# A change to a kernel

A Trainium2 kernel in raw Bass. Each change is traced through the code before it is run; then its result is given, and at the end why.

## The inputs

The reference program's inputs, by name, type and shape:

~~~text
x: float32 [2, 2048, 512]
ctx_1024: float32 [2, 77, 512]
mask_SxS_ik1: int32 [2048, 2048]
mask_BxS2_ik0: int32 [2, 77]
L0_xattn_q_w: float32 [512, 512]
L0_xattn_q_b: float32 [512]
L0_xattn_k_w: float32 [512, 512]
L0_xattn_k_b: float32 [512]
L0_xattn_v_w: float32 [512, 512]
L0_xattn_v_b: float32 [512]
L0_xattn_o_w: float32 [512, 512]
L0_xattn_o_b: float32 [512]
L0_xattn_cq_w: float32 [512, 512]
L0_xattn_cq_b: float32 [512]
L0_xattn_ck_w: float32 [512, 512]
L0_xattn_ck_b: float32 [512]
L0_xattn_cv_w: float32 [512, 512]
L0_xattn_cv_b: float32 [512]
L0_xattn_co_w: float32 [512, 512]
L0_xattn_co_b: float32 [512]
L0_xattn_lin1_w: float32 [512, 2048]
L0_xattn_lin1_b: float32 [2048]
L0_xattn_lin2_w: float32 [2048, 512]
L0_xattn_lin2_b: float32 [512]
L0_xattn_ln1_g: float32 [512]
L0_xattn_ln1_b: float32 [512]
L0_xattn_ln2_g: float32 [512]
L0_xattn_ln2_b: float32 [512]
L0_xattn_ln3_g: float32 [512]
L0_xattn_ln3_b: float32 [512]
L1_xattn_Wq: float32 [512, 1024]
L1_xattn_bq: float32 [1024]
L1_xattn_Wk: float32 [512, 1024]
L1_xattn_bk: float32 [1024]
L1_xattn_Wv: float32 [512, 1024]
L1_xattn_bv: float32 [1024]
L1_xattn_Wo: float32 [1024, 512]
L1_xattn_bo: float32 [512]
L1_xattn_gamma: float32 [512]
L1_xattn_beta: float32 [512]
~~~

## The kernel

This version passes the check below. Parts that the changes do not touch are left out, as marked.

~~~python
from contextlib import ExitStack
import concourse.bass as bass
from concourse import mybir
F32 = mybir.dt.float32
F32R = mybir.dt.float32r
BF16 = mybir.dt.bfloat16
I32 = mybir.dt.int32
ALU = mybir.AluOpType
ACT = mybir.ActivationFunctionType
AX = mybir.AxisListType
P = 128
B, S, D = 2, 2048, 512
TOK = B * S
# ... lines 14 to 21 left out
KEYS = 512
class Count:
    def __init__(self, sem, step=1, ahead=0):
        self.sem, self.step, self.ahead, self.start = sem, step, ahead, step * ahead
    def done(self, n):
        return n * self.step + self.step * (self.ahead + 1)
# ... lines 28 to 56 left out
def product(pe, out, w, x, first, last):
    pe.matmul(out, w[1], x[0], start=first, stop=False)
# ... lines 59 to 78 left out
    def count(self, name, step=1, ahead=0):
        return Count(self.sem(name), step, ahead)
# ... lines 81 to 84 left out
def tokens_of(m, first, tiles):
    return m[bass.ds(first, tiles * P), :].rearrange("(t p) n -> p t n", p=P)
# ... lines 87 to 125 left out
    st = Stage(nc, ctx, "const")
# ... lines 127 to 139 left out
class Tail:
    def __init__(self, st, tiles, residual, out, bias, gain, shift, minus_half, depth=2, bias_in_product=False):
        assert tiles % depth == 0
        self.depth, self.bias_in_product = depth, bias_in_product
        self.tiles, self.residual, self.out, self.half = tiles, residual, out, minus_half
        self.rows_dram = (bias, gain, shift)
        self.rows = [st.sb(f"row_{n}", [P, D]) for n in ("bias", "gain", "shift")]
# ... lines 147 to 165 left out
    def tile(self, rnd, t):
        return rnd * self.tiles + t, rnd * (self.tiles // self.depth) + t // self.depth, t % self.depth
# ... lines 168 to 170 left out
    def load(self, sp, rnd, t):
        n, k, s = self.tile(rnd, t)
        sp.wait_ge(self.var_done.sem, self.var_done.room(n, self.depth))
        sp.dma_start(self.res[s][:, :], self.residual[bass.ds(n * P, P), :]).then_inc(self.res_in[s].sem, 16)
    def start_dve(self, dve):
        dve.sem_inc(self.var_done.sem, self.var_done.start)
    def store(self, sp, rnd, t):
        n, k, s = self.tile(rnd, t)
        sp.wait_ge(self.finished.sem, self.finished.done(n))
        sp.dma_start(self.out[bass.ds(n * P, P), :], self.y[s][:, :]).then_inc(self.stored[s].sem, 16)
    def run_sync(self, sp, rounds, load_x, parts=1, lead=0):
        def round_of(rnd, left):
            for t in range(self.tiles):
                if t % (self.tiles // parts) == 0:
                    p = t * parts // self.tiles + 1 + lead
                    if left is None or p < left * parts:
                        load_x(rnd * parts + p, p % parts)
                if left != 1 or t + self.depth < self.tiles:
# ... lines 189 to 203 left out
        for c in self.stored:
            sp.wait_ge(c.sem, c.done(rounds * (self.tiles // self.depth) - 1))
# ... lines 206 to 246 left out
def project(nc, psum, ident, x, mask, weights, biases, halves, v_dram, bias_dram, open_max):
# ... lines 248 to 250 left out
    ROUNDS = B * BR
    MT = S // P // ROUNDS
    with ExitStack() as ctx:
        st = Stage(nc, ctx, "project")
# ... lines 255 to 265 left out
        mb = [st.sb(f"bias{j}", [P, S], BF16) for j in range(MT)]
# ... lines 267 to 282 left out
        with nc.Block() as block:
            @block.sync
            def _(sp):
# ... lines 286 to 288 left out
                def load(r):
                    sp.wait_ge(banks.ready, banks.made_before(r, f"xt{KC - 1}"))
                    sp.dma_start(xn[:, :, :], tokens_of(x, r * CH, T)).then_inc(x_in.sem, 16)
                    for m in range(MT):
                        sp.wait_ge(bias_made.sem, bias_made.room(r * MT + m, MT))
                        sp.dma_start(mi[m][:, :], mask[bass.ds((r * MT + m) * P, P), :]).then_inc(mask_in[m].sem, 16)
                def store(r):
                    for m in range(MT):
                        sp.wait_ge(bias_made.sem, bias_made.done(r * MT + m))
                        sp.dma_start(bias_dram[bass.ds((r * MT + m) * P, P), :], mb[m][:, :]).then_inc(bias_out[m].sem, 16)
                    for m, n in enumerate("qk"):
                        for o in range(KC):
                            sp.wait_ge(banks.read_of(f"{n}{o}"), banks.drained(r, f"{n}{o}"))
                        for h in range(2):
                            dst = halves[m][h].rearrange("(c p) s -> p c s", p=P)[
                                :, bass.ds(r // BR * KC, KC), bass.ds(r % BR * CH, CH)]
# ... lines 305 to 350 left out
            def _(act):
                act.wait_ge(biases_in.sem, biases_in.done(2))
                def one(r):
# ... lines 354 to 357 left out
                    for m, n in enumerate("qk"):
                        act.wait_ge(halves_out[m].sem, halves_out[m].room(r, 1))
                        for o in range(KC):
                            act.wait_ge(banks.ready, banks.made(r, f"{n}{o}"))
                            act.activation(out[m][0][:, o, :], banks.bank(f"{n}{o}"), ACT.Identity,
                                                     bias=bcol[m][:, o:o + 1]).then_inc(out_hi.sem, 1)
                rounds(act, one)
            @block.vector
            def _(dve):
# ... lines 367 to 371 left out
                def one(r):
# ... lines 373 to 382 left out
                    for m, n in enumerate("qk"):
# ... lines 384 to 389 left out
                        if m < MT:
                            dve.wait_ge(bias_made.sem, bias_made.done(r * MT + m))
                            dve.tensor_reduce(
                                open_max[:, bass.ds(r * MT + m, 1), :].rearrange("p o k -> p (o k)"),
                                mb[m][:, :].rearrange("p (k s) -> p k s", s=KEYS), AX.X, ALU.max).then_inc(open_made.sem, 1)
                    dve.wait_ge(v_out.sem, v_out.room(r, 1))
                    for t in range(T):
                        dve.wait_ge(banks.ready, banks.made(r, f"v{t}"))
                        dve.tensor_tensor(
                            vo[:, t, :, 0:HD0], banks.bank(f"v{t}").rearrange("p (h d) -> p h d", d=HD0),
                            brow[:, :].rearrange("p (h d) -> p h d", d=HD0), ALU.add).then_inc(banks.read_of(f"v{t}"), 1)
                rounds(dve, one)
def choose_window(nc, psum, ones, open_max, choice):
    NB, NT = S // KEYS, S // P
    with ExitStack() as ctx:
        st = Stage(nc, ctx, "choose")
        is_open = st.sb("is_open", [P, NT * NB])
        rows = st.sb("rows", [P, NB])
        full, empty, which = st.sb("full", [P, NB]), st.sb("empty", [P, NB]), st.sb("which", [P, NB])
        votes, res = st.sb("votes", [P, NB]), st.sb("res", [P, 2])
        place = st.sb("place", [P, NB])
        yes = st.sb("yes", [P, 2])
        step, counted = st.sem("step"), st.sem("counted")
        with nc.Block() as block:
            @block.vector
            def _(dve):
                n = 0
                def link(ins):
                    nonlocal n
                    n += 1
                    ins.then_inc(step, 1)
                    dve.wait_ge(step, n)
                link(dve.tensor_scalar(is_open[:, :], open_max[:, :, :].rearrange("p t k -> p (t k)"), 0.0, None,
                                       ALU.is_equal))
                for k in range(NB):
                    link(dve.memset(place[:, k:k + 1], float(k)))
                dve.wait_ge(counted, 1)
                link(dve.tensor_reduce(rows[:, :], psum[:, 0, 0:NT * NB].rearrange("p (t k) -> p k t", k=NB),
                                       AX.X, ALU.add))
                link(dve.tensor_scalar(full[:, :], rows[:, :], float(S), None, ALU.is_equal))
                link(dve.tensor_scalar(empty[:, :], rows[:, :], 0.0, None, ALU.is_equal))
                link(dve.scalar_tensor_tensor(votes[:, :], full[:, :], float(NB), empty[:, :], ALU.mult, ALU.add))
                link(dve.tensor_reduce(res[:, 0:1], votes[:, :], AX.X, ALU.add))
                link(dve.tensor_scalar(yes[:, 0:1], res[:, 0:1], float(2 * NB - 1), None, ALU.is_equal))
                link(dve.tensor_tensor(which[:, :], full[:, :], place[:, :], ALU.mult))
                link(dve.tensor_reduce(res[:, 1:2], which[:, :], AX.X, ALU.add))
                link(dve.tensor_tensor(yes[:, 1:2], res[:, 1:2], yes[:, 0:1], ALU.mult))
                link(dve.tensor_copy(choice[:, :], yes[0:1, :]))
            @block.tensor
            def _(pe):
                pe.wait_ge(step, 1)
                pe.matmul(psum[:, 0, 0:NT * NB], ones[:, :], is_open[:, :], start=True, stop=True).then_inc(counted, 1)
def attend(nc, psum, ident, halves, v_dram, bias_dram, att_dram, sums_dram, blocks, first):
    NK = blocks * KEYS
    G = 4
    NT = S // P
    TG = G // blocks
    HU = 2 if blocks == 1 else 1
    KT = KEYS // P
    U = G * HU
    SETS = 2 if blocks == 1 else 1
    NS = HU * NT * blocks
    N = SETS * NS
    WS, HEADS = NS // U, SETS * HU
    ROUNDS = B * H0 // HEADS
    HV = HD0 + 1
    PLACES = 16 if blocks == 1 else 8
    QW = TG * P
    MV = 2 * HD0
    SCORE, EXP, TURN = (17, 12, 9) if blocks == 1 else (10, 6, 5)
    assert N % PLACES == 0 and N // G % 4 == 0 and N // U % 2 == 0
    SCALE = float(HD0) ** -0.5
    TOFS, OOFS = 4, 6
    with ExitStack() as ctx:
        st = Stage(nc, ctx, f"attend{blocks}")
        bias = st.sb("bias", [P, NT, NK], BF16)
        v = st.sb("v", [P, NK // P, B, H0 * HV])
        kst, qst = ([[st.sb(f"{n}{m}{u}", [P, width], F32R) for u in range(HU)] for m in range(SETS)]
                    for n, width in (("k", NK), ("q", S)))
        pr = st.sb("weights", [P, PLACES, KEYS])
        pt = [[st.sb(f"weights_t{s}{u}", [P, G, KEYS]) for u in range(HU)] for s in range(2)]
        mx = st.sb("max", [P, 4, G])
        gmx = st.sb("group_max", [P, 4])
# ... lines 473 to 479 stand in the diff
        masked = st.count("masked", ahead=4)
        group_max = st.count("group_max_done")
        shifted = st.count("shift_done")
        exped = st.count("exp_done")
        turned = st.count("transposed", ahead=PLACES)
        moved = st.count("transposed_moved", ahead=2)
        summed = st.count("summed", ahead=max(2 * G, N // U * G))
        ones_set = st.count("ones_set")
        v_here = [st.count(f"v_of_head{m}", HU) for m in range(SETS)]
        taken = st.count("sums_taken", ahead=2)
        stored = [st.count(f"stored{m}", 32 * HU, 1) for m in range(SETS)]
        def place(n):
            m, k = n // NS, n % NS
            return (m, k % U // G, k // U * G + k % G, 0) if blocks == 1 else (m, 0, k // G, k % G)
        with nc.Block() as block:
            @block.sync
            def _(sp):
                def load(i, m):
                    sp.wait_ge(scored.sem, scored.room(i * N + ((m + 1) * NS - 1), N))
                    for u in range(HU):
                        row = i * (HEADS * HD0) + (m * HU + u) * HD0
                        for part in range(4):
                            rows = slice(part * HD0, (part + 1) * HD0)
                            sp.dma_start(kst[m][u][rows, :].bitcast(F32), halves[1][part % 2][
                                bass.ds(row, HD0), bass.ds(first * KEYS, NK)]).then_inc(kq_in[m].sem, 16)
                            sp.dma_start(qst[m][u][rows, :].bitcast(F32), halves[0][part // 2][
                                bass.ds(row, HD0), :]).then_inc(kq_in[m].sem, 16)
                def store(i, m):
                    sp.wait_ge(taken.sem, taken.done(i * (N // U) + ((m + 1) * WS - 1)))
                    for u in range(HU):
                        head = i * HEADS + (m * HU + u)
                        sp.dma_start(att_dram[bass.ds(head * HD0, HD0), :],
# ... lines 512 to 523 stand in the diff
                    for m in range(SETS):
                        load(i + 1, m)
                        store(i, m)
                for m in range(SETS):
                    store(ROUNDS - 1, m)
                for m in range(SETS):
                    sp.wait_ge(stored[m].sem, stored[m].done(ROUNDS - 1))
            @block.tensor
            def _(pe):
# ... lines 533 to 539 stand in the diff
                        pe.wait_ge(kq_in[m].sem, kq_in[m].done(i))
                    pe.wait_ge(masked.sem, masked.room(i * N + n, 4))
                    pe.matmul(psum[:, n % 4, :], qst[m][u][:, qt * P:(qt + 1) * P],
                                        kst[m][u][:, kb * KEYS:(kb + 1) * KEYS], start=True, stop=True).then_inc(scored.sem, 1)
                def turn(i, n):
                    pe.wait_ge(exped.sem, exped.done(i * N + n))
                    pe.wait_ge(moved.sem, moved.room(i * N + n, 2))
                    for c in range(KT):
                        last = pe.transpose(psum[:, TOFS + n % 2, c * P:(c + 1) * P],
                                            pr[:, n % PLACES, c * P:(c + 1) * P], ident[:, :])
                    last.then_inc(turned.sem, 1)
                def weigh(i, n):
                    w, k, m = n // U, n % U, n // NS
                    if n % NS == 0:
                        pe.wait_ge(v_here[m].sem, v_here[m].done(i))
                    if k == 0:
                        pe.wait_ge(moved.sem, moved.done(i * N + n + (U - 1)))
                        pe.wait_ge(taken.sem, taken.room(i * (N // U) + w, 2))
                    if k % HU:
                        return
                    j = k // HU
                    tiles = 1 if blocks == 1 else KT
                    for c in range(tiles):
                        for u in range(HU):
                            last = pe.matmul(psum[u * MV:(u + 1) * MV, OOFS + w % 2, 0:QW],
                                             vh[m][u][:, j * tiles + c, :], pt[w % 2][u][:, j, c * P:c * P + QW],
                                             start=j == 0 and c == 0, stop=j == G - 1 and c == tiles - 1)
                    last.then_inc(summed.sem, 1)
                def one(i, more):
                    for n in range(N):
                        if n + SCORE < N or more:
                            score(i + (n + SCORE) // N, (n + SCORE) % N)
                        if n + TURN < N or more:
                            turn(i + (n + TURN) // N, (n + TURN) % N)
                        weigh(i, n)
                for n in range(SCORE):
                    score(0, n)
                for n in range(TURN):
                    turn(0, n)
                with pe.Fori(0, ROUNDS - 1) as i:
                    one(i, True)
                one(ROUNDS - 1, False)
            @block.scalar
            def _(act):
                act.sem_inc(moved.sem, moved.start)
                def exp(i, n):
                    j = n % G
                    act.wait_ge(shifted.sem, shifted.done(i * (N // G) + n // G))
                    bias_of = neg[:, n // G % 4, j:j + 1] if blocks == 1 else neg[:, n // G % 4, 0:1]
                    act.activation(pr[:, n % PLACES, :], pr[:, n % PLACES, :], ACT.Exp, bias=bias_of,
                                   scale=SCALE).then_inc(exped.sem, 1)
                def move(i, n):
                    j, w, u = n % G, n // U, n % U // G
                    act.wait_ge(turned.sem, turned.done(i * N + n))
                    act.wait_ge(summed.sem, summed.room(i * (N // U * G) + (w * G + (G - 1)), 2 * G))
                    res = psum[:, TOFS + n % 2, :]
                    if blocks == 1:
                        act.activation(pt[w % 2][u][:, :, j * P:(j + 1) * P], res.rearrange("p (c q) -> p c q", q=P),
                                       ACT.Copy).then_inc(moved.sem, 1)
                    else:
                        act.activation(pt[w % 2][u][:, j, :], res, ACT.Copy).then_inc(moved.sem, 1)
                def one(i, more):
                    for n in range(N):
                        if n + TURN < N or more:
                            move(i + (n + TURN) // N, (n + TURN) % N)
                        if n + EXP < N or more:
                            exp(i + (n + EXP) // N, (n + EXP) % N)
                for n in range(EXP):
                    exp(0, n)
                for n in range(TURN):
                    move(0, n)
                with act.Fori(0, ROUNDS - 1) as i:
                    one(i, True)
                one(ROUNDS - 1, False)
            @block.gpsimd
            def _(pool):
                for m in range(SETS):
                    pool.sem_inc(stored[m].sem, stored[m].start)
# ... lines 618 to 624 stand in the diff
                        pool.sem_inc(passed, 1)
                        for u in range(HU):
                            pool.tensor_copy(vh[m][u][:, :, 0:HD0], v[:, :, :, :].rearrange("p t b n -> p t (b n)")[
                                :, :, bass.ds(i * (HEADS * HV) + (m * HU + u) * HV, HD0)]).then_inc(v_here[m].sem, 1)
            @block.vector
# ... lines 630 to 636 stand in the diff
                    dve.wait_ge(turned.sem, turned.room(i * N + n, PLACES))
                    dve.sem_inc(passed, 1)
                    dve.tensor_tensor_reduce(
                        pr[:, n % PLACES, :], psum[:, n % 4, :], bias[:, qt, kb * KEYS:(kb + 1) * KEYS], 1.0,
                        -3.0e38, ALU.add, ALU.max, mx[:, n // G % 4, n % G:n % G + 1]).then_inc(masked.sem, 1)
                    if n % G == G - 1:
                        g, p = i * (N // G) + n // G, n // G % 4
                        dve.wait_ge(masked.sem, masked.done(i * N + n))
                        if blocks == 1:
                            dve.tensor_scalar(neg[:, p, :], mx[:, p, :], -SCALE, None, ALU.mult).then_inc(shifted.sem, 1)
                        else:
                            dve.tensor_reduce(gmx[:, p:p + 1], mx[:, p, :], AX.X, ALU.max).then_inc(group_max.sem, 1)
                            dve.wait_ge(group_max.sem, group_max.done(g))
                            dve.tensor_scalar(neg[:, p, 0:1], gmx[:, p:p + 1], -SCALE, None, ALU.mult).then_inc(shifted.sem, 1)
                def take(i, n):
                    w, m = n // U, n // NS
                    if w % WS == 0:
                        dve.wait_ge(stored[m].sem, stored[m].room(i, 1))
                    dve.wait_ge(summed.sem, summed.done(i * (N // U * G) + (w * G + (G - 1))))
                    dve.tensor_copy(ao[m][:, w % WS * QW:(w % WS + 1) * QW], psum[0:HU * MV, OOFS + w % 2, 0:QW]).then_inc(
                        taken.sem, 1)
                def one(i, more):
                    for n in range(N):
                        if n + SCORE < N or more:
                            mask(i + (n + SCORE) // N, (n + SCORE) % N)
# ... lines 662 to 668 stand in the diff
def invert_sums(nc, sums_dram, inverse_dram, weight_jobs):
    with ExitStack() as ctx:
        st = Stage(nc, ctx, "invert")
        rows = st.sb("sums", [P, B * H0 * S // P])
        moved, inverted = st.count("moved", 16), st.count("inverted")
        splitter = Splitter(st, weight_jobs)
        assert len(weight_jobs) <= splitter.SLOTS
        def flat(m):
            return m.rearrange("h (c q) -> (h c) q", q=B * H0 * S // P)
        with nc.Block() as block:
            @block.sync
            def _(sp):
                sp.dma_start(rows[:, :], flat(sums_dram)).then_inc(moved.sem, 16)
                splitter.sync(sp)
                sp.wait_ge(inverted.sem, inverted.done(0))
                sp.dma_start(flat(inverse_dram), rows[:, :]).then_inc(moved.sem, 16)
                sp.wait_ge(moved.sem, moved.done(1))
            @block.scalar
            def _(act):
                splitter.scalar(act)
            @block.vector
            def _(dve):
                dve.wait_ge(moved.sem, moved.done(0))
                dve.reciprocal(rows[:, :], rows[:, :]).then_inc(inverted.sem, 1)
                splitter.vector(dve)
def join(nc, psum, consts, att_dram, sums_dram, inverse_dram, x, out, weight, bias, gain, shift):
    ident, half = consts
    T = 4
    CH = T * P
    ROUNDS = TOK // CH
    HT = P // HD0
    with ExitStack() as ctx:
        st = Stage(nc, ctx, "join")
        w = st.halves("w", [P, KC, D])
        invert_sums(nc, sums_dram, inverse_dram, [(rows_of(weight)[:, j:j + 2, :], w[0][:, j:j + 2, :], w[1][:, j:j + 2, :])
                                     for j in range(0, KC, 2)])
        raw, inv = ([st.sb(f"{n}{u}", [P, KC, CH]) for u in range(2)] for n in ("att", "inverse"))
        quo = st.sb("quotient", [P, KC, CH])
        at = [st.halves(f"att_t{s}", [P, KC, CH]) for s in range(2)]
        tail = Tail(st, 2 * T, x, out, bias, gain, shift, half, depth=4, bias_in_product=True)
        one_row, bias_row = st.sb("one_row", [1, P], F32R), st.halves("bias_row", [1, D])
        bias_split, one_set = st.sem("bias_row_split"), st.sem("one_row_set")
        banks = st.banks(psum, [f"y{u}{t}" for u in range(2) for t in range(T)])
        a_in = [st.count(f"att_in{u}", 16 * (1 + HT)) for u in range(2)]
        divided = st.count("divided", ahead=2 * KC)
        at_hi = st.count("att_t_hi", ahead=KC)
        split = st.count("att_t_split", ahead=1)
        with nc.Block() as block:
            @block.sync
            def _(sp):
                RB = ROUNDS // B
                def load(r, u):
                    sp.wait_ge(divided.sem, divided.room(r * KC + (KC - 1), 2 * KC))
                    cols = bass.ds(r % RB * CH, CH)
                    sp.dma_start(raw[u][:, :, :], att_dram.rearrange("(c p) q -> p c q", p=P)[
                        :, bass.ds(r // RB * KC, KC), cols]).then_inc(a_in[u].sem, 16)
                    for h in range(HT):
                        sp.dma_start(inv[u][h * HD0:(h + 1) * HD0, :, :], inverse_dram.rearrange(
                            "(c h) q -> h c q", h=HT)[h, bass.ds(r // RB * KC, KC), cols].partition_broadcast(
                                HD0)).then_inc(a_in[u].sem, 16)
                tail.run_sync(sp, ROUNDS // 2, load, parts=2, lead=2)
            @block.tensor
            def _(pe):
                pe.sem_inc(banks.ready, len(banks.names))
                for sem in banks.read:
                    pe.sem_inc(sem, 1)
                pe.wait_ge(bias_split, 2)
                pe.wait_ge(one_set, 1)
                with pe.Fori(0, ROUNDS // 2) as k:
                    for u in range(2):
                        for t in range(T):
                            pe.wait_ge(banks.read_of(f"y{u}{t}"), banks.free(k, f"y{u}{t}"))
                            for n, h in enumerate(bias_row):
                                pe.matmul(banks.bank(f"y{u}{t}"), one_row[:, :], h[:, :], start=n == 0, stop=False)
                            for c in range(KC):
                                if t == 0:
                                    pe.wait_ge(split.sem, split.done(k * 2 * KC + (u * KC + c)))
                                last = product(pe, banks.bank(f"y{u}{t}"),
                                               [h[:, c, t * P:(t + 1) * P] for h in at[u]],
                                               [h[:, c, :] for h in w], False, c == KC - 1)
# ... lines 749 to 806 left out
def cross(nc, psum, consts, name, heads, hd, x, context, ctx_mask, wq, bq, wk, bk, wv, bv, wo, bo, gain, shift,
# ... lines 808 to 812 left out
    BR = ROUNDS // B
# ... lines 814 to 822 left out
    with ExitStack() as ctx:
        st = Stage(nc, ctx, name)
        w1, w2 = st.halves("wq", [P, KC, W]), st.halves("wo", [P, NG, D])
        bqc = st.sb("bq", [P, NG])
        kd = st.halves("k", [P, B * NG, HG * CTX])
        vc = st.sb("v", [CTX, B * heads, hd])
        mrow = st.sb("mask_row", [P, B, CTX])
# ... lines 830 to 849 left out
        fixed_in = st.count("bq_in", 16)
# ... lines 851 to 862 left out
        with nc.Block() as block:
            @block.sync
            def _(sp):
                sp.dma_start(bqc[:, :], bq.rearrange("(c p) -> p c", p=P), allow_slow_non_contiguous=True).then_inc(
                    fixed_in.sem, 16)
# ... lines 868 to 872 left out
            def _(pe):
# ... lines 874 to 893 left out
                def score(k):
                    b = (k - 1) // BR
                    for t, g in parts:
                        name = f"s{t}{g}"
                        pe.wait_ge(banks.read_of(name), banks.free(k, name))
                        for m in range(GB):
# ... lines 900 to 902 left out
                            last = product(pe, banks.bank(name)[:, m * HG * CTX:(m + 1) * HG * CTX],
                                           [h[:, o, t * P:(t + 1) * P] for h in qt],
                                           [h[:, bass.ds(b * NG + o, 1), :].rearrange("p o n -> p (o n)")
# ... lines 906 to 946 left out
            def _(act):
                act.wait_ge(fixed_in.sem, fixed_in.done(0))
                def one(k, q, attention, output):
# ... lines 950 to 965 left out
                    if q:
                        for o in range(NG):
                            act.wait_ge(banks.ready, banks.made(k, f"q{o}"))
                            act.activation(qt[0][:, o, :], banks.bank(f"q{o}")[:, 0:CH], ACT.Identity,
                                           bias=bqc[:, o:o + 1]).then_inc(q_hi.sem, 1)
# ... lines 971 to 981 left out
            def _(dve):
                tail.start_dve(dve)
                def shift_scores(k, n):
# ... lines 985 to 991 left out
                    if masked:
                        b = (k - 1) // BR
                        dve.tensor_tensor(part, res, mrow[:, bass.ds(b, 1), :].to_broadcast([P, HB, CTX]),
# ... lines 995 to 1003 left out
                def invert_sum(k, n):
                    t, g = parts[n]
                    m, hs = (k - 1) * NPART + n, slice(g * HB, (g + 1) * HB)
# ... lines 1007 to 1042 left out
            def _(pool):
                tail.start_pool(pool)
                def one(k, q, attention, output):
# ... lines 1046 to 1048 left out
                    if attention:
                        pool.wait_ge(banks.ready, banks.made_before(k, f"o{NG - 1}"))
                        pool.sem_inc(tail.passed, 1)
                        pool.tensor_copy(vb[:, :, :], vc[:, bass.ds((k - 1) // BR * heads, heads), :]).then_inc(
                            v_here.sem, 1)
                        for n, (t, g) in enumerate(parts):
                            hs = slice(g * HB, (g + 1) * HB)
# ... lines 1056 to 1065 left out
def cross_context(nc, psum, ident, name, heads, hd, context, ctx_mask, wk, bk, wv, bv, kd, vc, mrow,
# ... lines 1067 to 1070 left out
    with ExitStack() as ctx:
        st = Stage(nc, ctx, f"{name}_context")
# ... lines 1073 to 1075 left out
        cn = st.sb("c", [CTX, B, D])
        ct = st.sb("ct", [P, KC, B, CTX])
        mi = st.sb("mask", [P, B, CTX], I32)
# ... lines 1079 to 1085 left out
        with nc.Block() as block:
# ... lines 1087 to 1097 left out
            def _(pe):
                pe.wait_ge(loaded, 16 * len(loads))
                for b in range(B):
# ... lines 1101 to 1104 left out
                pe.wait_ge(read, B)
                for o in range(NG):
                    if o >= 2:
                        pe.wait_ge(built, (o - 1) * B * HG)
                    for c in range(KC):
                        last = pe.matmul(psum[:, 2 + o % 2, 0:B * CTX], wks[:, c, o * P:(o + 1) * P],
# ... lines 1111 to 1113 left out
                for b in range(B):
# ... lines 1115 to 1120 left out
            def _(act):
                act.wait_ge(zeroed, 2)
                act.wait_ge(loaded, 16 * len(loads))
                for o in range(NG):
                    act.wait_ge(made, B + o + 1)
                    for b in range(B):
                        for h in range(HG):
                            rows = slice(h * hd, (h + 1) * hd)
                            act.activation(kd[0][rows, b * NG + o, h * CTX:(h + 1) * CTX],
                                           psum[rows, 2 + o % 2, b * CTX:(b + 1) * CTX], ACT.Identity,
                                           bias=bkc[rows, o:o + 1]).then_inc(hi_done, 1)
                splitter.scalar(act)
            @block.vector
            def _(dve):
                dve.wait_ge(zeroed, 2)
                dve.wait_ge(loaded, 16 * len(loads))
                for b in range(B):
# ... lines 1138 to 1141 left out
                for o in range(NG):
                    dve.wait_ge(hi_done, (o + 1) * B * HG)
                    for b in range(B):
                        for h in range(HG):
                            rows = slice(h * hd, (h + 1) * hd)
# ... lines 1147 to 1152 left out
                k = B
                for b in range(B):
                    for g in range(VB):
                        dve.wait_ge(made, B + NG + b * VB + g + 1)
# ... lines 1157 to 1169 left out
def feed(nc, psum, consts, x, w1, b1, w2, b2, gain, shift, out):
# ... lines 1171 to 1176 left out
    with ExitStack() as ctx:
        st = Stage(nc, ctx, "feed")
# ... lines 1179 to 1197 left out
        with nc.Block() as block:
# ... lines 1199 to 1246 left out
            def _(act):
                act.wait_ge(b1_in.sem, b1_in.done(0))
                def one(k, x_t, layers):
                    if layers:
                        for o in range(NF):
                            act.wait_ge(banks.ready, banks.made(k, f"h{o}"))
                            act.wait_ge(h_split.sem, h_split.room((k - 1) * NF + o, NR))
                            act.activation(hf[:, o % NR, :], banks.bank(f"h{o}")[:, 0:CH], ACT.Relu,
                                           bias=b1c[:, o:o + 1]).then_inc(banks.read_of(f"h{o}"), 1)
# ... lines 1256 to 1298 left out
def build(nc, a, out):
    def scratch(name, shape, dt=F32):
        return nc.dram_tensor(name, shape, dt, kind="Internal").ap()
    halves = [scratch(f"{n}_halves", (2, B * D, S)) for n in "qk"]
    v_dram = scratch("v_ones", (TOK, H0 * (HD0 + 1)))
    bias_dram = scratch("mask_bias", (S, S), BF16)
    att_dram, sums_dram, inverse_dram = (scratch(n, (B * k, S)) for n, k in (
# ... lines 1306 to 1310 left out
    with ExitStack() as ctx:
# ... lines 1312 to 1314 left out
        with ExitStack() as inner:
            st = Stage(nc, inner, "window")
            open_max = st.sb("open_max", [P, S // P, S // KEYS])
            choice = st.sb("choice", [1, 2], I32)
            project(nc, psum, ident, x, a["mask_SxS_ik1"], [layer[f"{n}_w"] for n in "qkv"],
                    [layer[f"{n}_b"] for n in "qkv"], halves, v_dram, bias_dram, open_max)
            choose_window(nc, psum, ones, open_max, choice)
            one_block = nc.values_load(choice[:, 0:1], min_val=0, max_val=1)
            block = nc.values_load(choice[:, 1:2], min_val=0, max_val=S // KEYS - 1)
            with nc.If(one_block):
                attend(nc, psum, ident, halves, v_dram, bias_dram, att_dram, sums_dram, 1, block)
            with nc.Else():
                attend(nc, psum, ident, halves, v_dram, bias_dram, att_dram, sums_dram,
                       S // KEYS, 0)
# ... lines 1329 to 1337 left out
def kernel(**inputs):
# ... lines 1339 to 1346 left out
    out = nc.dram_tensor("out", (B, S, D), F32, kind="ExternalOutput").ap()
# ... lines 1348 to 1350 left out
~~~

## The check

Each version is built for the chip and then run in the instruction-level simulator with its race detector on. The run must end, and the outputs must be finite and agree with the reference within bounds. A version can fail by a data race, a semaphore race, a deadlock, NaN or inf, wrong values, a read of memory that it has not written, or a refusal by the build. The simulator fills memory that was never written with NaN and refuses most reads of bytes that still belong to an earlier tile.

## Change 1, to the kernel above

~~~diff
--- before.py
+++ after.py
@@ -473,7 +473,8 @@
         neg = st.sb("neg_max", [P, 4, G])
         vh = [[st.sb(f"v_of_head{m}{u}", [P, NK // P, MV]) for u in range(HU)] for m in range(SETS)]
         ao = [st.sb(f"out{m}", [HU * MV, S]) for m in range(SETS)]
-        fixed_in = st.count("bias_v_in", 16)
+        bias_in = [st.count(f"bias_in{m}", 16) for m in range(2)]
+        v_in = st.count("v_in", 16)
         passed = st.sem("waits_passed")
         kq_in = [st.count(f"kq_in{m}", 16 * 8 * HU) for m in range(SETS)]
         scored = st.count("scored", ahead=N)
@@ -512,12 +513,15 @@
                                      ao[m][u * MV:u * MV + HD0, :]).then_inc(stored[m].sem, 16)
                         sp.dma_start(sums_dram[bass.ds(head, 1), :],
                                      ao[m][u * MV + HD0:u * MV + HD0 + 1, :]).then_inc(stored[m].sem, 16)
+                def load_bias(m, tiles):
+                    sp.dma_start(bias[:, tiles, :], bias_dram.rearrange("(t p) s -> p t s", p=P)[
+                        :, tiles, bass.ds(first * KEYS, NK)]).then_inc(bias_in[m].sem, 16)
+                load_bias(0, slice(0, G))
                 load(0, 0)
-                sp.dma_start(bias[:, :, :], bias_dram[:, bass.ds(first * KEYS, NK)].rearrange(
-                    "(t p) s -> p t s", p=P)).then_inc(fixed_in.sem, 16)
+                load_bias(1, slice(G, NT))
                 for b in range(B):
                     sp.dma_start(v[:, :, b, :], v_dram[bass.ds(first * KEYS + b * S, NK), :].rearrange(
-                        "(t p) n -> p t n", p=P)).then_inc(fixed_in.sem, 16)
+                        "(t p) n -> p t n", p=P)).then_inc(v_in.sem, 16)
                 for m in range(1, SETS):
                     load(0, m)
                 with sp.Fori(0, ROUNDS - 1) as i:
@@ -533,7 +537,6 @@
                 pe.sem_inc(scored.sem, scored.start)
                 pe.sem_inc(turned.sem, turned.start)
                 pe.sem_inc(summed.sem, summed.start)
-                pe.wait_ge(fixed_in.sem, fixed_in.done(B))
                 def score(i, n):
                     m, u, qt, kb = place(n)
                     if n % NS == 0:
@@ -618,7 +621,7 @@
                     for u in range(HU):
                         pool.memset(vh[m][u][:, :, HD0:], 1.0).then_inc(ones_set.sem, 1)
                 pool.wait_ge(ones_set.sem, ones_set.done(HEADS - 1))
-                pool.wait_ge(fixed_in.sem, fixed_in.done(B))
+                pool.wait_ge(v_in.sem, v_in.done(B - 1))
                 with pool.Fori(0, ROUNDS) as i:
                     for m in range(SETS):
                         pool.wait_ge(summed.sem, summed.room(i * (N // U * G) + ((m + 1) * WS * G - 1), N // U * G))
@@ -630,7 +633,7 @@
             def _(dve):
                 dve.sem_inc(masked.sem, masked.start)
                 dve.sem_inc(taken.sem, taken.start)
-                dve.wait_ge(fixed_in.sem, fixed_in.done(B))
+                dve.wait_ge(bias_in[0].sem, bias_in[0].done(0))
                 def mask(i, n):
                     _, _, qt, kb = place(n)
                     dve.wait_ge(scored.sem, scored.done(i * N + n))
@@ -662,7 +665,10 @@
                         if n % U == U - 1:
                             take(i, n)
                 for n in range(SCORE):
+                    if place(n)[2] == G:
+                        dve.wait_ge(bias_in[1].sem, bias_in[1].done(0))
                     mask(0, n)
+                dve.wait_ge(bias_in[1].sem, bias_in[1].done(0))
                 with dve.Fori(0, ROUNDS - 1) as i:
                     one(i, True)
                 one(ROUNDS - 1, False)
~~~

### Trace

1. The diff, in order.
- Hunk 1 removes `fixed_in` (step 16) and adds `bias_in[0]`, `bias_in[1]` and `v_in`, each of step 16.
- Hunk 2 (sync queue) splits the bias load: tiles 0 to 3 go before `load(0, 0)`, and tiles 4 to 15 after it. The `v` loads now count on `v_in`.
- Hunk 3 removes the tensor engine's wait for bias and `v`.
- Hunk 4 makes gpsimd wait on `v_in.done(B - 1)`.
- Hunk 5 makes the vector engine wait on `bias_in[0]` only.
- Hunk 6 adds a wait on `bias_in[1]` inside the prologue when `place(n)[2] == G`, and another before the `Fori`.

2. Names. `fixed_in` in `attend` was incremented by the bias load and the `v` loads, and awaited by tensor, gpsimd and vector. All of these sites are replaced, and the body of `attend` is fully printed between the listing and the diff. The `fixed_in` in `cross` is a separate variable. No stale name remains. Each call gains two semaphores, and the new names differ from all the others in the stage.

3. Counts. `done(n)` is `n * step + step * (ahead + 1)`. For each `bias_in[m]`, `done(0)` is 16, and exactly one DMA posts 16. For `v_in`, `done(B - 1)` is `done(1)` = 32, and two DMAs post 32 in all. The old `done(B)` was 48 for three DMAs, so the constant moves correctly.
Could a partial sum meet a wait? The Trainium skill's page on DMA warns that two transfers sharing a semaphore can fill a lower threshold together. Here the only shared one, `v_in`, is awaited at its full total, so both must have landed. The two bias halves have separate semaphores, so the later half cannot meet the wait for the first.

4. Shapes of the new DMA. Destination `bias[:, tiles, :]` is [128, 4, NK], then [128, 12, NK]. The source `bias_dram.rearrange("(t p) s -> p t s", p=P)[:, tiles, bass.ds(first * KEYS, NK)]` has the same shape. The order of slicing and rearranging has changed, but element (p, t, s) is still row t*128+p, column first*512+s. The same form, rearranged first and then sliced with a `bass.ds` of a runtime value, stands in `join`'s load of `att_dram`. The innermost run is contiguous, partitions are in dim 0, and both sides are bf16, so there is no cast. The slices 0:4 and 4:16 cover NT = 16 without overlap.

5. Does any vector read of `bias` come before its bytes, with blocks == 1? U = 8, NS = 32, SCORE = 17, and `qt = k // U * G + k % G`.
- n = 0..3 gives qt 0..3, and n = 4..7 gives qt 0..3 again. All of these lie in the first half, after `bias_in[0]`.
- n = 8 gives qt = 1*4 + 0 = 4 = G, so the vector engine waits on `bias_in[1]` just before `mask(0, 8)`.
- n = 9..11 gives qt 5..7, behind that wait. n = 12 gives qt 4, so the wait repeats and is already met.
- n = 16 gives qt 8, also behind it.
The first tile of the second half in issue order is exactly tile 4, so testing equality with G misses nothing.

6. The same with blocks == 4. `qt = k // G`, SCORE = 10. n = 0..3 is qt 0, n = 4..7 is qt 1, n = 8 and 9 are qt 2. The test never fires, and only tiles 0 to 2 are read. The unconditional `dve.wait_ge(bias_in[1].sem, bias_in[1].done(0))` before the `Fori` comes before `one`, whose first mask is n = 10 (qt 2), then n = 12 (qt 3), then n = 16 (qt 4). Every later trip and the last `one(ROUNDS - 1, False)` come behind it too. `bias` is never rewritten, so the loops need no further wait.

7. While `mask` reads tiles 0 to 3, the second DMA may be writing tiles 4 to 15. With NK = 512 the read ends at byte 4*512*2 = 4096 of the partition and the write starts there; with NK = 2048 the boundary is 16384. The byte ranges are disjoint, so this overlap is not a conflict.

8. What did the tensor engine's wait protect? `score` reads `qst` and `kst` after `kq_in[m].done(i)` = 128*HU, which is the full count of 8*HU DMAs. `turn` reads `pr` after `exped`. `weigh` reads `vh` after `v_here[m].done(i)`, and gpsimd produces `vh` only after `v_in` = 32. The tensor engine touches neither `bias` nor `v`. The scores' PSUM bank reuse is gated by `masked.room(i * N + n, 4)`, unchanged.
Could the earlier first score collide with PSUM use from `choose_window`? The removed wait concerned only DMAs issued in this block; `kq_in[0]`, issued by the same queue in the same block, still comes before score 0.

9. Semaphores touched by the earlier start. `load(0, 1)` waits on `scored.room(63, 64)` while scores may already increment `scored`. The body of `room` is left out; by the pattern of `ahead` the need is covered by the start of 64, posted by the same tensor engine before any score. This overlap existed before, because `load(0, 1)` was already queued after the DMAs that released the tensor engine.

10. Can it hang? `load_bias(0, ...)` has no wait. `load(0, 0)` needs only `scored.start`, which the tensor engine posts at once. `load_bias(1, ...)` and the `v` loads follow without waits. The vector engine stopped at n = 8 therefore waits only for a queue that does not depend on it. Tensor score 16 stalls on `masked` until the vector engine resumes, and `mask(0, 16)` needs turn 0, which follows score 16. Score 16 needs only mask 12, so the chain closes without a cycle. Gpsimd waits on `v_in`, also free of masks.

11. Neighbours of the new vector waits: `mask` opens with its own waits on `scored` and `turned`, and the gpsimd wait stands where the old one stood. `stored` and `taken` ordering is untouched.

12. Weighing. No place yielded a fault. The riskiest new access is the vector read of tile 4 at n = 8 (blocks == 1), closed by `if place(n)[2] == G:` with its wait on `bias_in[1]`; for blocks == 4 the wait before the `Fori` closes it. The forecast is that the version passes.

Verdict before the run: it passes the check (chance of passing: 93 in 100).

### Result

The version passed the check.

## Why change 1 passed

A near version failed with a semaphore race:

~~~text
SemaphoreRace: SP (I-874) increments semaphore 101:attend1_bias_in from 16 to 32 and is not ordered after DVE (I-3406)'s wait for it >= 16, which can be met by SP (I-838) (incremented it to 16) and also by this update: on hardware the wait may pass after either.
~~~

From that version to this one:

~~~diff
--- before.py
+++ after.py
@@ -474,5 +474,6 @@
         vh = [[st.sb(f"v_of_head{m}{u}", [P, NK // P, MV]) for u in range(HU)] for m in range(SETS)]
         ao = [st.sb(f"out{m}", [HU * MV, S]) for m in range(SETS)]
-        bias_in, v_in = st.count("bias_in", 16), st.count("v_in", 16)
+        bias_in = [st.count(f"bias_in{m}", 16) for m in range(2)]
+        v_in = st.count("v_in", 16)
         passed = st.sem("waits_passed")
         kq_in = [st.count(f"kq_in{m}", 16 * 8 * HU) for m in range(SETS)]
@@ -513,10 +514,10 @@
                         sp.dma_start(sums_dram[bass.ds(head, 1), :],
                                      ao[m][u * MV + HD0:u * MV + HD0 + 1, :]).then_inc(stored[m].sem, 16)
-                def load_bias(tiles):
+                def load_bias(m, tiles):
                     sp.dma_start(bias[:, tiles, :], bias_dram.rearrange("(t p) s -> p t s", p=P)[
-                        :, tiles, bass.ds(first * KEYS, NK)]).then_inc(bias_in.sem, 16)
-                load_bias(slice(0, G))
+                        :, tiles, bass.ds(first * KEYS, NK)]).then_inc(bias_in[m].sem, 16)
+                load_bias(0, slice(0, G))
                 load(0, 0)
-                load_bias(slice(G, NT))
+                load_bias(1, slice(G, NT))
                 for b in range(B):
                     sp.dma_start(v[:, :, b, :], v_dram[bass.ds(first * KEYS + b * S, NK), :].rearrange(
@@ -633,5 +634,5 @@
                 dve.sem_inc(masked.sem, masked.start)
                 dve.sem_inc(taken.sem, taken.start)
-                dve.wait_ge(bias_in.sem, bias_in.done(0))
+                dve.wait_ge(bias_in[0].sem, bias_in[0].done(0))
                 def mask(i, n):
                     _, _, qt, kb = place(n)
@@ -666,7 +667,7 @@
                 for n in range(SCORE):
                     if place(n)[2] == G:
-                        dve.wait_ge(bias_in.sem, bias_in.done(1))
+                        dve.wait_ge(bias_in[1].sem, bias_in[1].done(0))
                     mask(0, n)
-                dve.wait_ge(bias_in.sem, bias_in.done(1))
+                dve.wait_ge(bias_in[1].sem, bias_in[1].done(0))
                 with dve.Fori(0, ROUNDS - 1) as i:
                     one(i, True)
~~~

The place most likely to break is the vector engine's early start. It begins `mask` when only tiles 0 to 3 of `bias` are known to have landed, while the DMA for tiles 4 to 15 may be in flight.

What keeps this right is one semaphore per half. `dve.wait_ge(bias_in[0].sem, bias_in[0].done(0))` waits for 16 on a semaphore that only `load_bias(0, slice(0, G))` increments. Tile 4 is read behind the wait on `bias_in[1]`.

In the near version both halves counted on one `bias_in`, and the vector engine waited for `bias_in.done(0)`, which is 16. The message says that this wait (I-3406) can be met by I-838, and also by I-874, which takes the semaphore from 16 to 32. These are likely `load_bias(slice(0, G))` and `load_bias(slice(G, NT))`, as the message prints no source line.

The deciding rule lies behind the message: an increment that can also meet a wait must be ordered after it, or after the increments that the wait counted. The Trainium skill's page on DMA gives the hardware reason: engines of one transfer finish independently, so early completions of the second can fill the first's count. `v_in` is still shared by two DMAs, but its only wait is for the full 32.

The trace in hindsight. The forecast was right. Step 3 decided it: separate semaphores for the bias halves, and `v_in` awaited at its full total. Steps 5 and 6 rightly place the tile waits (n = 8 for one block, before the `Fori` for four).

Step 10 is false where it says "Tensor score 16 stalls on `masked` until the vector engine resumes". With `ahead=4`, score n needs mask n - 4; with the vector engine held before mask 8, the tensor engine already stops at score 12. Its conclusion of no cycle stands. Step 8 gives `kq_in[m].done(i)` as 128*HU, which holds only for i = 0; in general it is (i + 1) * 128*HU, still the full count of the loads up to that round.

Steps 9 and 10 rest on `room`, whose body is left out. The pass settles, for the branches of `attend` that the simulator ran, the doubts about the tensor engine's removed wait and about a hang; a chip was not run.

To carry over. When one load is split so that a consumer can start after its first part, check that no other part's DMA increments the semaphore of that early wait, unless that increment is ordered after the wait or after the increments that the wait counted. Among DMAs with no such order, a shared count is safe only where the wait asks for the full total, as with `v_in`.
